# A change to a kernel

A Trainium2 kernel in Tile for eight cores. Each change is traced through the code before it is run; then its result is given, and at the end why.

## The inputs

From the reference program:

~~~python
kernel_name = 'mk_prb_d1_jaxref_r4_d8c6cd'
~~~

The reference program's inputs, by name, type and shape, before any split over the cores:

~~~text
L0_attn_x: bfloat16 [8, 1024, 256]
L0_attn_in_proj_w: bfloat16 [1160, 256]
L0_attn_conv_w: bfloat16 [640, 4]
L0_attn_conv_b: bfloat16 [640]
L0_attn_dt_bias: bfloat16 [8]
L0_attn_lambda_base: bfloat16 [8, 32]
L0_attn_theta_base: bfloat16 [8, 32]
L0_attn_theta_w1: bfloat16 [256, 48]
L0_attn_theta_w2: bfloat16 [48, 256]
L0_attn_viscosity_eta: bfloat16 [8, 32]
L0_attn_D: bfloat16 [8]
L0_attn_norm_w: bfloat16 [512]
L0_attn_out_proj_w: bfloat16 [256, 512]
L0_ffn_router_w: bfloat16 [256, 8]
L0_ffn_router_b: bfloat16 [8]
L0_ffn_expert_w: bfloat16 [8, 256, 256]
L0_ffn_expert_b: bfloat16 [8, 256]
~~~

## The kernel

This version passes the check below. Lines that stand in the diff are not repeated here, as marked.

~~~python
from contextlib import ExitStack
import concourse.tile as tile
from concourse import mybir
BF = mybir.dt.bfloat16
F32 = mybir.dt.float32
ACT = mybir.ActivationFunctionType
ALU = mybir.AluOpType
AX = mybir.AxisListType
PI = 3.14159265
TWO_PI = 6.283185
INV_2PI = 1.0 / 6.283185307179586
MAGIC = 12582912.0
LIM = 85.0
CORES = ("core_a", "core_b", "hbm")
def input_shard_spec():
    return {"L0_attn_x": (CORES, None, None)}
def bc(ap, axis, n):
    u = ap.unsqueeze(axis)
    shape = list(u.shape)
    shape[axis] = n
    return u.to_broadcast(shape)
def kernel(tc, ins, outs):
    nc = tc.nc
    out = outs[0]
    V, S, G, T, Y = nc.vector, nc.scalar, nc.gpsimd, nc.tensor, nc.sync
    x_d = ins["L0_attn_x"]
    win_d = ins["L0_attn_in_proj_w"]
    cw_d = ins["L0_attn_conv_w"]
    cb_d = ins["L0_attn_conv_b"]
# ... lines 30 to 35 stand in the diff
        wpa = early.enter_context(tc.sbuf_pool(name="worka", bufs=2))
        pp = es.enter_context(tc.psum_pool(name="ps", bufs=8))
        dp = es.enter_context(tc.tile_pool(name="dram", bufs=1, space=tile.bass.MemoryType.DRAM))
        es.enter_context(nc.allow_non_contiguous_dma(reason="small parameter loads"))
        es.enter_context(nc.allow_low_precision(reason="bf16 operands"))
        def C(name, shape, dt=BF):
            return cp.tile(shape, dt, name=name)
        def A(name, shape, dt=BF, tag=None):
            return ap_.tile(shape, dt, name=name, tag=tag or name)
        def ps(shape, dt=F32):
            full = pp.tile([128, 512] if dt == F32 else [128, 1024], dt, name="psb", tag="psb")
            n = 1
            for s in shape[1:]:
                n *= s
            ap = full[: shape[0], :n]
            if len(shape) == 3:
                ap = ap.rearrange("p (a b) -> p a b", a=shape[1])
            elif len(shape) == 4:
                ap = ap.rearrange("p (a b c) -> p a b c", a=shape[1], b=shape[2])
# ... lines 55 to 138 stand in the diff
                V.bn_stats(st[:, n], x_sb[:, n])
# ... lines 140 to 152 stand in the diff
                    T.transpose(p0[:, kk, n * 128 : n * 128 + 128], x_sb[:, 4 * hf + n, kk * 128 : kk * 128 + 128], ident[:])
            S.copy(xT[:, :, 512 * hf : 512 * hf + 512], p0)
        wdtT = A("wdtT", [128, 2, 8])
# ... lines 156 to 176 stand in the diff
        V.tensor_copy(dhl[:, 0], dtf)
        V.tensor_tensor(dhl[:, 1], dtf, dhl[:, 0], ALU.subtract)
        pdt = ps([128, 128], BF)
        T.transpose(pdt, dhl[:].rearrange("p a b -> p (a b)"), ident[:])
        dtT = A("dtT", [128, 128])
# ... lines 182 to 247 stand in the diff
        def bcproj(hf):
            sl = slice(512 * hf, 512 * hf + 512)
            p = ps([128, 512])
            for i, (k, kk) in enumerate([(k, kk) for k in range(4) for kk in range(2)]):
                T.matmul(p, wbT[:, kk, k], xnT[:, kk, 1 + k + 512 * hf : 513 + k + 512 * hf], start=i == 0, stop=i == 7)
            S.activation(bcs[:, sl], p, ACT.Silu, bias=cbbc[:])
# ... lines 254 to 290 stand in the diff
            for kk in range(2):
# ... lines 292 to 303 stand in the diff
                T.matmul(p, wzxT[:, kk, i * 512 + c * 128 : i * 512 + c * 128 + 128], xnT[:, kk, 4 + 512 * hf : 516 + 512 * hf], start=kk == 0, stop=kk == 1)
            return p
        def xproj(hf):
            for c in range(4):
                S.copy(xin[:, c, 4 + 512 * hf : 516 + 512 * hf], proj(1, hf, c))
        def zproj(hf):
            for c in range(4):
                S.activation(zs[:, c, 512 * hf : 512 * hf + 512], proj(0, hf, c), ACT.Silu)
        def conv(n):
            p = ps([128, 512])
            T.matmul(p, ones[0:1, :], cbx[:], start=True, stop=False, skip_group_check=True)
# ... lines 315 to 363 stand in the diff
            for e in range(8):
# ... lines 365 to 394 stand in the diff
            for dd in range(2):
                T.transpose(p[:, c, dd * 128 : dd * 128 + 128], wo[:, dd, c * 128 : c * 128 + 128], ident[:])
        for c in range(4):
            V.tensor_scalar(woT[:, c], p[:, c], nw[:, c : c + 1], None, ALU.mult)
# ... lines 399 to 477 stand in the diff
~~~

## The check

Each version is built for the chip and then run in the instruction-level simulator with its race detector on. The run must end, and the outputs must be finite and agree with the reference within bounds. A version can fail by a data race, a semaphore race, a deadlock, NaN or inf, wrong values, a read of memory that it has not written, or a refusal by the build. The simulator fills memory that was never written with NaN and refuses most reads of bytes that still belong to an earlier tile. Tile gives a tile its slot at its first write; tiles of one tag take their slots in the order in which the code first writes them, while other ready work may be reordered; a deadlock over slots is found when the kernel is built. The race detector takes semaphore waits and drains, with what follows from them, as order. Queue order serves between TensorE's matmuls and transposes, except in the row-tile case below; on another engine it does not order a compute instruction's write after an earlier compute instruction's read, whatever the distance. It also counts as data races, when nothing orders them, two engines on one PSUM bank and 32-partition quadrant, reads included; two matmuls from different row tiles of one tiling mode into one bank and quadrant; and two Pool instructions in which different Q7 cores both read or both write the same 16 partitions, the cores being counted from each operand's start partition. A wait on an engine's compute instruction covers its earlier compute instructions. Most reads of SBUF or PSUM bytes last written under another tensor's name are refused, padding included.

## Change 1, to the kernel above

~~~diff
--- before.py
+++ after.py
@@ -30,6 +30,8 @@
     with ExitStack() as es:
         cp = es.enter_context(tc.sbuf_pool(name="const", bufs=1))
         wpc = es.enter_context(tc.sbuf_pool(name="workc", bufs=2))
+        xpool = es.enter_context(tc.sbuf_pool(name="xpool", bufs=2))
+        es.enter_context(tc.manual_schedule())
         early = ExitStack()
         es.callback(early.close)
         ap_ = early.enter_context(tc.sbuf_pool(name="early", bufs=1))
@@ -55,84 +57,79 @@
             return ap
         x_sb = C("x_sb", [128, 8, 256])
         xv = x_d[0].rearrange("(n p) d -> p n d", p=128)
+        xn = A("xn", [128, 8, 256], tag="xn_dg")
+        xT = A("xT", [128, 2, 1024], tag="xT_wzxT")
+        t1a = A("t1a", [49, 1024])
+        wbk = A("wbk", [128, 4, 256], tag="wbk_bcs")
+        wbT = A("wbT", [128, 2, 4, 128], tag="wbT_wo")
+        wzx = A("wzx", [128, 8, 256])
+        xin = A("xin", [128, 4, 1028])
+        wdt = A("wdt", [8, 256])
+        w1 = A("w1", [128, 2, 48])
+        w2a = A("w2a", [49, 256])
+        wbc = A("wbc", [128, 256])
+        cwall = A("cwall", [128, 5, 4])
+        etlb = A("etlb", [128, 2, 2])
+        cbbc = A("cbbc", [128, 1])
+        dtb = A("dtb", [128, 8])
+        rw = A("rw", [128, 2, 8])
+        rbb = A("rbb", [128, 8])
+        db = A("db", [128, 8])
+        cbx = A("cbx", [1, 512])
+        nw = A("nw", [128, 4])
+        ew = C("ew", [128, 2, 8, 256])
+        eb = C("eb", [8, 256])
+        ident = C("ident", [128, 128])
+        ones = C("ones", [128, 128])
+        negh = C("negh", [128, 8], F32)
+        mask = C("mask", [128, 128])
+        dmat = C("dmat", [128, 2, 2, 2, 128])
+        ud = C("ud", [128, 2, 2, 2, 1024])
+        S.preload_act_table_set("natural_log_exp_and_others")
         Y.dma_start(x_sb[:, 0:4], xv[:, 0:4])
         S.dma_start(x_sb[:, 4:8], xv[:, 4:8])
-        wdt = A("wdt", [8, 256])
         Y.dma_start(wdt[:], win_d[1152:1160])
-        dtb = A("dtb", [128, 8])
-        G.dma_start(dtb[:], ins["L0_attn_dt_bias"][:].partition_broadcast(128))
-        rw = A("rw", [128, 2, 8])
+        S.dma_start(cwall[:], cw_d.rearrange("(c p) k -> p c k", p=128))
+        Y.dma_start(wbc[:], win_d[1024:1152])
+        Y.dma_start(w1[:], ins["L0_attn_theta_w1"].rearrange("(c p) e -> p c e", p=128))
         S.dma_start(rw[:], ins["L0_ffn_router_w"].rearrange("(c p) e -> p c e", p=128))
-        w1 = A("w1", [128, 2, 48])
-        Y.dma_start(w1[:], ins["L0_attn_theta_w1"].rearrange("(c p) e -> p c e", p=128))
-        w2a = A("w2a", [49, 256])
         Y.dma_start(w2a[:48], ins["L0_attn_theta_w2"][:, :])
         S.dma_start(w2a[48:49], ins["L0_attn_theta_base"].rearrange("h k -> (h k)").unsqueeze(0))
-        wbc = A("wbc", [128, 256])
-        Y.dma_start(wbc[:], win_d[1024:1152])
-        cwall = A("cwall", [128, 5, 4])
-        S.dma_start(cwall[:], cw_d.rearrange("(c p) k -> p c k", p=128))
-        etlb = A("etlb", [128, 2, 2])
-        G.dma_start(etlb[:, 0], ins["L0_attn_viscosity_eta"].rearrange("(c j) k -> (j k) c", j=4))
-        G.dma_start(etlb[:, 1], ins["L0_attn_lambda_base"].rearrange("(c j) k -> (j k) c", j=4))
-        cbbc = A("cbbc", [128, 1])
+        S.dma_start(etlb[:, 0], ins["L0_attn_viscosity_eta"].rearrange("(c j) k -> (j k) c", j=4))
+        S.dma_start(etlb[:, 1], ins["L0_attn_lambda_base"].rearrange("(c j) k -> (j k) c", j=4))
+        Y.dma_start(wzx[:, 4:8], win_d[512:1024].rearrange("(c p) d -> p c d", p=128))
+        Y.dma_start(cbx[:], cb_d[0:512].unsqueeze(0))
+        Y.dma_start(wzx[:, 0:4], win_d[0:512].rearrange("(c p) d -> p c d", p=128))
+        for kk in range(2):
+            Y.dma_start(ew[:, kk], ins["L0_ffn_expert_w"][:, kk * 128 : kk * 128 + 128].rearrange("e p d -> p e d"))
+        Y.dma_start(eb[:], ins["L0_ffn_expert_b"][:, :])
+        Y.dma_start(nw[:], ins["L0_attn_norm_w"].rearrange("(c p) -> p c", p=128))
+        G.memset(negh[:], -0.5)
+        G.memset(ident[:], 1.0)
+        G.affine_select(ident[:], ident[:], [[-1, 128]], ALU.is_equal, 0.0, base=0, channel_multiplier=1)
+        G.dma_start(dtb[:], ins["L0_attn_dt_bias"][:].partition_broadcast(128))
+        G.dma_start(rbb[:], ins["L0_ffn_router_b"][:].partition_broadcast(128))
+        G.dma_start(db[:], ins["L0_attn_D"][:].partition_broadcast(128))
         for g in range(2):
             for r in range(2):
                 q = g * 2 + r
                 G.dma_start(cbbc[32 * q : 32 * q + 32], cb_d[512 + 64 * g : 576 + 64 * g].rearrange("(k r) -> k r", r=2)[:, r : r + 1])
-        rbb = A("rbb", [128, 8])
-        G.dma_start(rbb[:], ins["L0_ffn_router_b"][:].partition_broadcast(128))
-        db = A("db", [128, 8])
-        G.dma_start(db[:], ins["L0_attn_D"][:].partition_broadcast(128))
-        wzx = A("wzx", [128, 8, 256])
-        Y.dma_start(wzx[:, 4:8], win_d[512:1024].rearrange("(c p) d -> p c d", p=128))
-        cbx = A("cbx", [1, 512])
-        Y.dma_start(cbx[:], cb_d[0:512].unsqueeze(0))
-        ew = C("ew", [128, 2, 8, 256])
-        for kk in range(2):
-            Y.dma_start(ew[:, kk], ins["L0_ffn_expert_w"][:, kk * 128 : kk * 128 + 128].rearrange("e p d -> p e d"))
-        eb = C("eb", [8, 256])
-        Y.dma_start(eb[:], ins["L0_ffn_expert_b"][:, :])
-        Y.dma_start(wzx[:, 0:4], win_d[0:512].rearrange("(c p) d -> p c d", p=128))
-        wo = A("wo", [128, 2, 512])
-        Y.dma_start(wo[:], ins["L0_attn_out_proj_w"].rearrange("(c p) e -> p c e", p=128))
-        nw = A("nw", [128, 4])
-        Y.dma_start(nw[:], ins["L0_attn_norm_w"].rearrange("(c p) -> p c", p=128))
-        ident = C("ident", [128, 128])
-        V.memset(ident[:], 1.0)
-        G.affine_select(ident[:], ident[:], [[-1, 128]], ALU.is_equal, 0.0, base=0, channel_multiplier=1)
-        ones = C("ones", [128, 128])
         V.memset(ones[:], 1.0)
-        negh = C("negh", [128, 8], F32)
-        V.memset(negh[:], -0.5)
         one8 = A("one8", [128, 8], F32)
         V.memset(one8[:], 1.0)
-        on512 = A("on512", [128, 512])
-        V.memset(on512[:], 1.0)
         lim = A("lim", [128, 128])
         V.memset(lim[:], LIM)
         hpi = A("hpi", [128, 1], F32)
         V.memset(hpi[:], PI / 2)
         wei = A("wei", [128, 8], F32)
-        G.iota(wei[:], [[-1, 8]], base=8, channel_multiplier=0, allow_small_or_imprecise_dtypes=True)
-        sel = A("sel", [128, 8, 2, 4, 32])
-        selb = wpa.tile([128, 8, 2, 4, 32], BF, name="selb", tag="xe")
-        V.memset(sel[:], 1.0)
-        V.memset(selb[:], 1.0)
-        pat = [[-8, 8], [-4, 2], [-1, 4], [0, 32]]
-        G.affine_select(sel[:], sel[:], pat, ALU.is_equal, 0.0, base=0, channel_multiplier=1)
-        G.affine_select(selb[:], selb[:], pat, ALU.is_equal, 0.0, base=-64, channel_multiplier=1)
-        V.tensor_tensor(sel[:], sel[:], selb[:], ALU.add)
-        mask = C("mask", [128, 128])
-        V.memset(mask[:], 1.0)
-        G.affine_select(mask[:], mask[:], [[1, 128]], ALU.is_ge, 0.0, base=0, channel_multiplier=-1)
+        xnT = C("xnT", [128, 2, 1028])
+        V.memset(xnT[:, :, 0:4], 0.0)
+        V.memset(xin[:, :, 0:4], 0.0)
+        id2 = A("id2", [128, 64])
+        sel = A("sel", [128, 64, 32])
         st = A("st", [128, 8, 6], F32)
         mv = A("mv", [128, 8, 2], F32)
         rstd = A("rstd", [128, 8], F32)
-        xn = A("xn", [128, 8, 256], tag="xn_dg")
-        xT = A("xT", [128, 2, 1024], tag="xT_wzxT")
-        xnT = C("xnT", [128, 2, 1028])
-        V.memset(xnT[:, :, 0:4], 0.0)
         for hf in range(2):
             sl = slice(4 * hf, 4 * hf + 4)
             for n in range(4 * hf, 4 * hf + 4):
@@ -140,13 +137,11 @@
                 V.bn_aggr(mv[:, n], st[:, n])
             V.tensor_scalar(rstd[:, sl], mv[:, sl, 1], 1e-5, None, ALU.add)
             G.tensor_tensor(rstd[:, sl], rstd[:, sl], negh[:, 0:4], ALU.pow)
+        V.tensor_tensor(id2[:], ident[:, 0:64], ident[:, 64:128], ALU.add)
+        S.copy(sel[:], bc(id2[:], 2, 32))
+        for hf in range(2):
             for n in range(4 * hf, 4 * hf + 4):
                 V.tensor_scalar(xn[:, n], x_sb[:, n], mv[:, n, 0:1], rstd[:, n : n + 1], ALU.subtract, ALU.mult)
-            p1 = ps([128, 2, 512], BF)
-            for kk in range(2):
-                for n in range(4):
-                    T.transpose(p1[:, kk, n * 128 : n * 128 + 128], xn[:, 4 * hf + n, kk * 128 : kk * 128 + 128], ident[:])
-            V.tensor_copy(xnT[:, :, 4 + 512 * hf : 516 + 512 * hf], p1)
             p0 = ps([128, 2, 512], BF)
             for kk in range(2):
                 for n in range(4):
@@ -156,21 +151,46 @@
         pw = ps([128, 2, 8], BF)
         for kk in range(2):
             T.transpose(pw[:, kk], wdt[:, kk * 128 : kk * 128 + 128], ident[:8, :8])
-        V.tensor_copy(wdtT[:], pw)
+        for hf in range(2):
+            p1 = ps([128, 2, 512], BF)
+            for kk in range(2):
+                for n in range(4):
+                    T.transpose(p1[:, kk, n * 128 : n * 128 + 128], xn[:, 4 * hf + n, kk * 128 : kk * 128 + 128], ident[:])
+            V.tensor_copy(xnT[:, :, 4 + 512 * hf : 516 + 512 * hf], p1)
+            if hf == 0:
+                V.tensor_copy(wdtT[:], pw)
+        G.iota(wei[:], [[-1, 8]], base=8, channel_multiplier=0, allow_small_or_imprecise_dtypes=True)
+        G.memset(t1a[:], 1.0)
+        G.memset(mask[:], 1.0)
+        G.affine_select(mask[:], mask[:], [[1, 128]], ALU.is_ge, 0.0, base=0, channel_multiplier=-1)
         pr = ps([128, 8, 16])
         for n in range(8):
             for kk in range(2):
                 T.matmul(pr[:, n, 8:16], xnT[:, kk, 4 + n * 128 : 132 + n * 128], wdtT[:, kk], start=kk == 0, stop=kk == 1)
-        for n in range(8):
-            for kk in range(2):
-                T.matmul(pr[:, n, 0:8], xT[:, kk, n * 128 : n * 128 + 128], rw[:, kk], start=kk == 0, stop=kk == 1)
+        pt1 = []
+        for hf in range(2):
+            p = ps([48, 512])
+            for kk in range(2):
+                T.matmul(p, w1[:, kk], xnT[:, kk, 4 + 512 * hf : 516 + 512 * hf], start=kk == 0, stop=kk == 1)
+            pt1.append(p)
         da = A("da", [128, 8, 8], F32)
         dab = A("dab", [128, 8, 8], F32)
-        dt = C("dt", [128, 8, 8], F32)
+        dt = A("dt", [128, 8, 8], F32)
         V.tensor_tensor(da[:], pr[:, :, 8:16], bc(dtb[:], 1, 8), ALU.add)
         V.scalar_tensor_tensor(dab[:], da[:], -1.0, da[:], ALU.mult, ALU.max)
         S.activation(dab[:], dab[:], ACT.Exp, scale=-1.0)
         S.activation(dab[:], dab[:], ACT.Ln, bias=one8[:, 0:1])
+        S.preload_act_table_set("silu_and_others")
+        for hf in range(2):
+            S.activation(t1a[:48, 512 * hf : 512 * hf + 512], pt1[hf], ACT.Tanh)
+        for n in range(8):
+            for kk in range(2):
+                T.matmul(pr[:, n, 0:8], xT[:, kk, n * 128 : n * 128 + 128], rw[:, kk], start=kk == 0, stop=kk == 1)
+        pcs = ps([128, 8])
+        for kk in range(2):
+            T.matmul(pcs, ones[:], rw[:, kk], start=kk == 0, stop=kk == 1)
+        for k in range(4):
+            V.tensor_scalar(wbk[:, k], wbc[:], cwall[:, 4, k : k + 1], None, ALU.mult)
         V.scalar_tensor_tensor(dt[:], da[:], 0.0, dab[:], ALU.max, ALU.add)
         dhl = A("dhl", [128, 2, 64])
         dtf = dt[:].rearrange("p n h -> p (n h)")
@@ -182,66 +202,98 @@
         V.tensor_copy(dtT[:], pdt)
         etl = A("etl", [128, 2, 2], F32)
         V.tensor_copy(etl[:], etlb[:])
-        t1a = A("t1a", [49, 1024])
-        V.memset(t1a[:], 1.0)
-        for hf in range(2):
-            p = ps([48, 512])
-            for kk in range(2):
-                T.matmul(p, w1[:, kk], xnT[:, kk, 4 + 512 * hf : 516 + 512 * hf], start=kk == 0, stop=kk == 1)
-            S.activation(t1a[:48, 512 * hf : 512 * hf + 512], p, ACT.Tanh)
+        pwb = ps([128, 2, 4, 128], BF)
+        for kk in range(2):
+            for k in range(4):
+                T.transpose(pwb[:, kk, k], wbk[:, k, kk * 128 : kk * 128 + 128], ident[:])
+        lg = A("lg", [128, 8, 8], F32)
+        l2 = A("l2", [128, 8, 8], F32)
+        l3 = A("l3", [128, 8, 8], F32)
+        lm = A("lm", [128, 8], F32)
+        gate = A("gate", [128, 8], F32)
+        oh = A("oh", [128, 8, 8])
+        cs = A("cs", [128, 8], F32)
+        ohT = C("ohT", [8, 1024])
+        ohd = dp.tile([8, 8, 128], BF, name="ohd")
+        def router1():
+            V.tensor_copy(cs[:], pcs)
+            V.tensor_tensor(l2[:], bc(cs[:], 1, 8), bc(mv[:, :, 0], 2, 8), ALU.mult)
+            V.tensor_tensor(lg[:], pr[:, :, 0:8], l2[:], ALU.subtract)
+            V.tensor_tensor(lg[:], lg[:], bc(rstd[:], 2, 8), ALU.mult)
+            V.tensor_tensor(lg[:], lg[:], bc(rbb[:], 1, 8), ALU.add)
+            V.tensor_reduce(lm[:], lg[:], AX.X, ALU.max)
+            V.tensor_tensor(lg[:], lg[:], bc(lm[:], 2, 8), ALU.subtract)
+            V.scalar_tensor_tensor(l3[:], lg[:], 0.0, bc(wei[:], 1, 8), ALU.is_ge, ALU.mult)
+            V.tensor_reduce(lm[:], l3[:], AX.X, ALU.max)
+            V.tensor_tensor(l3[:], l3[:], bc(lm[:], 2, 8), ALU.is_equal)
+        def router2():
+            V.tensor_reduce(gate[:], l2[:], AX.X, ALU.add)
+            V.reciprocal(gate[:], gate[:])
+            V.tensor_tensor(oh[:], l3[:], bc(gate[:], 2, 8), ALU.mult)
+            poh = ps([8, 1024], BF)
+            for n in range(8):
+                T.transpose(poh[:, n * 128 : n * 128 + 128], oh[:, n], ident[:])
+            V.tensor_copy(ohT[:], poh)
+            Y.dma_start(ohd[:].rearrange("n e t -> e n t"), ohT[:].rearrange("e (n t) -> e n t", n=8))
         eu = A("eu", [128, 2, 1024])
         ev = A("ev", [128, 2, 1024])
         co = A("co", [128, 2, 1024])
         si = A("si", [128, 2, 1024])
         ldt = A("ldt", [128, 2, 1024], F32)
         plast = A("plast", [128, 2], F32)
-        def theta(hf):
+        FD = C("FD", [128, 2, 8], F32)
+        class Th:
+            pass
+        def theta_a(hf):
+            ths = []
             for h in range(2):
+                th = Th()
                 sl = slice(512 * hf, 512 * hf + 512)
-                p = ps([128, 512])
-                T.matmul(p, w2a[:, h * 128 : h * 128 + 128], t1a[:, sl], start=True, stop=True)
+                th.p = ps([128, 512])
+                T.matmul(th.p, w2a[:, h * 128 : h * 128 + 128], t1a[:, sl], start=True, stop=True)
                 q = ps([128, 4, 128])
                 for n in range(4):
-                    T.matmul(q[:, n], sel[:, 4 * hf + n, h].rearrange("p j k -> p (j k)"), dtT[:], start=True, stop=True)
-                q = q.rearrange("p n t -> p (n t)")
-                thc = wpa.tile([128, 512], F32, name="thc", tag="thc")
-                thd = wpa.tile([128, 512], F32, name="thd", tag="thd")
-                V.tensor_scalar(thc[:], p, PI / 2, -PI / 2, ALU.min, ALU.max)
-                S.activation(ldt[:, h, sl], thc[:], ACT.Square)
-                V.scalar_tensor_tensor(thd[:], thc[:], INV_2PI, q, ALU.mult, ALU.mult)
-                ph = wpa.tile([128, 512], F32, name="ph", tag="ph")
+                    i = 8 * (4 * hf + n) + 4 * h
+                    T.matmul(q[:, n], sel[:, i : i + 4].rearrange("p j k -> p (j k)"), dtT[:], start=True, stop=True)
+                th.q = q.rearrange("p n t -> p (n t)")
+                th.dtr = wpa.tile([128, 512], F32, name="dtr", tag="dtr", bufs=4)
+                th.thc = wpa.tile([128, 512], F32, name="thc", tag="thc", bufs=3)
+                th.thd = wpa.tile([128, 512], F32, name="thd", tag="thd", bufs=3)
+                th.ph = th.thc
+                V.tensor_scalar(th.thc[:], th.p, PI / 2, -PI / 2, ALU.min, ALU.max)
+                S.activation(ldt[:, h, sl], th.thc[:], ACT.Square)
+                S.copy(th.dtr[:], th.q)
+                G.tensor_scalar(ldt[:, h, sl], ldt[:, h, sl], etl[:, 0, h : h + 1], etl[:, 1, h : h + 1], ALU.mult, ALU.add)
+                G.tensor_tensor(ldt[:, h, sl], ldt[:, h, sl], th.dtr[:], ALU.mult)
+                V.scalar_tensor_tensor(th.thd[:], th.thc[:], INV_2PI, th.q, ALU.mult, ALU.mult)
+                ths.append(th)
+            for h in range(2):
+                th = ths[h]
                 init = 0.0 if hf == 0 else plast[:, h : h + 1]
-                V.tensor_tensor_scan(ph[:], on512[:], thd[:], init, ALU.mult, ALU.add)
+                V.tensor_tensor_scan(th.ph[:], bc(one8[:, 0], 1, 512), th.thd[:], init, ALU.mult, ALU.add)
                 if hf == 0:
-                    V.tensor_copy(plast[:, h : h + 1], ph[:, 511:512])
-                G.tensor_scalar(ldt[:, h, sl], ldt[:, h, sl], etl[:, 0, h : h + 1], etl[:, 1, h : h + 1], ALU.mult, ALU.add)
-                V.tensor_tensor(ldt[:, h, sl], ldt[:, h, sl], q, ALU.mult)
+                    V.tensor_copy(plast[:, h : h + 1], th.ph[:, 511:512])
+                V.tensor_scalar(th.thd[:], th.ph[:], MAGIC, MAGIC, ALU.add, ALU.subtract)
+                G.tensor_tensor(th.ph[:], th.ph[:], th.thd[:], ALU.subtract)
                 for n in range(4):
                     tl = slice(512 * hf + 128 * n, 512 * hf + 128 * n + 128)
                     V.tensor_tensor_scan(ldt[:, h, tl], ldt[:, h, tl], lim[:], 0.0, ALU.add, ALU.min)
-                V.tensor_scalar(thd[:], ph[:], MAGIC, MAGIC, ALU.add, ALU.subtract)
-                V.tensor_tensor(ph[:], ph[:], thd[:], ALU.subtract)
-                S.activation(si[:, h, sl], ph[:], ACT.Sin, scale=TWO_PI)
-                S.activation(thd[:], ph[:], ACT.Abs)
-                S.activation(co[:, h, sl], thd[:], ACT.Sin, scale=-TWO_PI, bias=hpi[:])
-            return sl
-        def exps(hf):
+            return ths
+        def theta_sin(hf, ths):
+            sl = slice(512 * hf, 512 * hf + 512)
+            for h in range(2):
+                th = ths[h]
+                S.activation(si[:, h, sl], th.ph[:], ACT.Sin, scale=TWO_PI)
+                S.activation(th.thd[:], th.ph[:], ACT.Abs)
+                S.activation(co[:, h, sl], th.thd[:], ACT.Sin, scale=-TWO_PI, bias=hpi[:])
+        def theta_exp(hf, ths):
             sl = slice(512 * hf, 512 * hf + 512)
             S.activation(eu[:, :, sl], ldt[:, :, sl], ACT.Exp, scale=-1.0)
             S.activation(ev[:, :, sl], ldt[:, :, sl], ACT.Exp)
-        wbk = A("wbk", [128, 4, 256], tag="wbk_bcs")
-        for k in range(4):
-            V.tensor_scalar(wbk[:, k], wbc[:], cwall[:, 4, k : k + 1], None, ALU.mult)
-        wbT = A("wbT", [128, 2, 4, 128])
-        p = ps([128, 2, 4, 128], BF)
-        for kk in range(2):
-            for k in range(4):
-                T.transpose(p[:, kk, k], wbk[:, k, kk * 128 : kk * 128 + 128], ident[:])
-        for kk in range(2):
-            S.copy(
-                wbT[:, kk].rearrange("p t (g r k) -> p (t g) r k", g=2, r=2),
-                p[:, kk].rearrange("p t (g k r) -> p (t g) r k", g=2, r=2),
-            )
+            a, b = (1, 5) if hf == 0 else (5, 8)
+            S.activation(FD[:, :, a:b], ldt[:].rearrange("p h (n t) -> p h n t", t=128)[:, :, a - 1 : b - 1, 127], ACT.Exp, scale=-1.0)
+            for h in range(2):
+                G.tensor_tensor(ev[:, h, sl], ev[:, h, sl], ths[h].dtr[:], ALU.mult)
         bcs = A("bcs", [128, 1024], tag="wbk_bcs")
         bcd = dp.tile([2, 4, 32, 512], BF, name="bcd")
         rep = A("rep", [128, 4, 1024])
@@ -254,37 +306,33 @@
             Y.dma_start(bcd[hf].rearrange("q k t -> (q k) t"), bcs[:, sl])
             for j in range(4):
                 Y.dma_start(rep[32 * j : 32 * j + 32, :, sl], bcd[hf].rearrange("q k t -> k q t"))
-        ud = C("ud", [128, 2, 2, 2, 1024])
-        G.memset(ud[:], 0.0)
         vv = C("vv", [128, 2, 2, 1024])
         uu = C("uu", [128, 2, 2, 1024])
-        FD = C("FD", [128, 2, 8], F32)
-        def uv(hf):
+        def uv(hf, g):
             sl = slice(512 * hf, 512 * hf + 512)
             def W(nm):
-                return wpa.tile([128, 2, 512], BF, name=nm, tag=nm, bufs=2 if nm == "ta" else 1)
+                return wpa.tile([128, 2, 512], BF, name=nm, tag=nm, bufs=1)
             def rp(q):
                 return bc(rep[:, q, sl], 1, 2)
-            esu, esv = W("esu"), W("esv")
-            ecu, ecv = eu[:, :, sl], ev[:, :, sl]
-            V.tensor_tensor(esu[:], ecu, si[:, :, sl], ALU.mult)
-            V.tensor_tensor(ecu, ecu, co[:, :, sl], ALU.mult)
-            V.tensor_tensor(esv[:], ecv, si[:, :, sl], ALU.mult)
-            V.tensor_tensor(ecv, ecv, co[:, :, sl], ALU.mult)
-            esu, esv = esu[:], esv[:]
+            e, tr = (ev, "es") if g else (eu, "es")
+            es_ = W(tr)
+            ec = e[:, :, sl]
+            V.tensor_tensor(es_[:], ec, si[:, :, sl], ALU.mult)
+            V.tensor_tensor(ec, ec, co[:, :, sl], ALU.mult)
+            es_ = es_[:]
             Br, Bi, Cr, Ci = rp(0), rp(1), rp(2), rp(3)
-            for dst, a, b, c, d, op in (
-                (uu[:, 0], Cr, ecu, Ci, esu, ALU.subtract),
-                (uu[:, 1], Cr, esu, Ci, ecu, ALU.add),
-                (vv[:, 0], Br, ecv, Bi, esv, ALU.add),
-                (vv[:, 1], Br, esv, Bi, ecv, ALU.subtract),
-            ):
+            if g == 0:
+                todo = ((uu[:, 0], Cr, ec, Ci, es_, ALU.subtract), (uu[:, 1], Cr, es_, Ci, ec, ALU.add))
+            else:
+                todo = ((vv[:, 0], Br, ec, Bi, es_, ALU.add), (vv[:, 1], Br, es_, Bi, ec, ALU.subtract))
+            for dst, a, b, c, d, op in todo:
                 ta, tb = W("ta"), W("tb")
                 V.tensor_tensor(ta[:], b, a, ALU.mult)
                 V.tensor_tensor(tb[:], d, c, ALU.mult)
                 V.tensor_tensor(dst[:, :, sl], ta[:], tb[:], op)
-            for j in range(4):
-                Y.dma_start(ud[32 * j : 32 * j + 32, :, :, j % 2, sl].rearrange("p a b t -> p (a b) t"), uu[32 * j : 32 * j + 32, :, :, sl].rearrange("p a b t -> p (a b) t"))
+            if g == 0:
+                for j in range(4):
+                    Y.dma_start(ud[32 * j : 32 * j + 32, :, :, j % 2, sl].rearrange("p a b t -> p (a b) t"), uu[32 * j : 32 * j + 32, :, :, sl].rearrange("p a b t -> p (a b) t"))
         wzxT = A("wzxT", [128, 2, 1024], tag="xT_wzxT")
         def wz_t(i):
             p = ps([128, 2, 512], BF)
@@ -292,12 +340,8 @@
                 for c in range(4):
                     T.transpose(p[:, kk, c * 128 : c * 128 + 128], wzx[:, 4 * i + c, kk * 128 : kk * 128 + 128], ident[:])
             S.copy(wzxT[:, :, 512 * i : 512 * i + 512], p)
-        xin = A("xin", [128, 4, 1028])
-        G.memset(xin[:, :, 0:4], 0.0)
-        dg = A("dg", [128, 4, 4, 128], tag="xn_dg")
         zs = C("zs", [128, 4, 1024])
-        xd = C("xd", [128, 8, 512])
-        xD = C("xD", [128, 8, 512])
+        xs = C("xs", [128, 8, 512])
         def proj(i, hf, c):
             p = ps([128, 512])
             for kk in range(2):
@@ -315,49 +359,19 @@
             for c in range(4):
                 for k in range(4):
                     T.matmul(p[:, c * 128 : c * 128 + 128], xin[:, c, 1 + k + n * 128 : 129 + k + n * 128], dg[:, c, k], start=False, stop=c == 3 and k == 3, skip_group_check=True)
-            xs = wpa.tile([128, 512], BF, name="xs", tag="xs", bufs=2)
-            S.activation(xs[:], p, ACT.Silu)
-            x3 = xs[:].rearrange("p (h e) -> p h e", h=8)
-            G.tensor_tensor(xd[:, n].rearrange("p (h e) -> p h e", h=8), x3, bc(dt[:, n], 2, 64), ALU.mult)
-            G.tensor_tensor(xD[:, n].rearrange("p (h e) -> p h e", h=8), x3, bc(db[:], 2, 64), ALU.mult)
-        lg = A("lg", [128, 8, 8], F32)
-        l2 = A("l2", [128, 8, 8], F32)
-        lm = A("lm", [128, 8], F32)
-        gate = A("gate", [128, 8], F32)
-        oh = A("oh", [128, 8, 8])
-        cs = A("cs", [128, 8], F32)
-        ohT = C("ohT", [8, 1024])
-        ohd = dp.tile([8, 8, 128], BF, name="ohd")
-        def router():
-            pcs = ps([128, 8])
-            for kk in range(2):
-                T.matmul(pcs, ones[:], rw[:, kk], start=kk == 0, stop=kk == 1)
-            V.tensor_copy(cs[:], pcs)
-            V.tensor_tensor(l2[:], bc(cs[:], 1, 8), bc(mv[:, :, 0], 2, 8), ALU.mult)
-            V.tensor_tensor(lg[:], pr[:, :, 0:8], l2[:], ALU.subtract)
-            V.tensor_tensor(lg[:], lg[:], bc(rstd[:], 2, 8), ALU.mult)
-            V.tensor_tensor(lg[:], lg[:], bc(rbb[:], 1, 8), ALU.add)
-            V.tensor_reduce(lm[:], lg[:], AX.X, ALU.max)
-            V.tensor_tensor(lg[:], lg[:], bc(lm[:], 2, 8), ALU.subtract)
-            S.activation(l2[:], lg[:], ACT.Exp)
-            V.tensor_reduce(gate[:], l2[:], AX.X, ALU.add)
-            V.reciprocal(gate[:], gate[:])
-            V.scalar_tensor_tensor(l2[:], lg[:], 0.0, bc(wei[:], 1, 8), ALU.is_ge, ALU.mult)
-            V.tensor_reduce(lm[:], l2[:], AX.X, ALU.max)
-            V.tensor_tensor(l2[:], l2[:], bc(lm[:], 2, 8), ALU.is_equal)
-            V.tensor_tensor(oh[:], l2[:], bc(gate[:], 2, 8), ALU.mult)
-            poh = ps([8, 1024], BF)
-            for n in range(8):
-                T.transpose(poh[:, n * 128 : n * 128 + 128], oh[:, n], ident[:])
-            V.tensor_copy(ohT[:], poh)
-            Y.dma_start(ohd[:].rearrange("n e t -> e n t"), ohT[:].rearrange("e (n t) -> e n t", n=8))
+            S.activation(xs[:, n], p, ACT.Silu)
         t0 = C("t0", [128, 8, 256], F32)
-        def moe(n):
-            o = wpa.tile([128, 8, 128], BF, name="ohb", tag="ohb", bufs=2)
-            Y.dma_start(o[:].rearrange("p e t -> p (e t)"), ohd[n].rearrange("e t -> (e t)").partition_broadcast(128))
-            xe = wpa.tile([128, 2, 8, 128], BF, name="xe", tag="xe", bufs=2)
-            for kk in range(2):
-                (G if n % 4 else V).tensor_tensor(xe[:, kk], bc(xnT[:, kk, 4 + n * 128 : 132 + n * 128], 1, 8), o[:], ALU.mult)
+        ohbs = {}
+        def ohb_load(m):
+            o = xpool.tile([128, 2, 8, 128], BF, name="ohb", tag="ohb")
+            Y.dma_start(o[:].rearrange("p n e t -> p (n e t)"), ohd[2 * m : 2 * m + 2].rearrange("n e t -> (n e t)").partition_broadcast(128))
+            ohbs[2 * m], ohbs[2 * m + 1] = o[:, 0], o[:, 1]
+        def moe_xe(n, E):
+            xe = xpool.tile([128, 2, 8, 128], BF, name="xe", tag="xe")
+            for kk in range(2):
+                E.tensor_tensor(xe[:, kk], bc(xnT[:, kk, 4 + n * 128 : 132 + n * 128], 1, 8), ohbs[n], ALU.mult)
+            return xe
+        def moe_mm(n, xe):
             pm = ps([128, 256])
             T.matmul(pm, ident[:], x_sb[:, n], start=True, stop=False)
             T.matmul(pm, ohT[:, n * 128 : n * 128 + 128], eb[:], start=False, stop=False)
@@ -365,30 +379,55 @@
                 for kk in range(2):
                     T.matmul(pm, xe[:, kk, e], ew[:, kk, e], start=False, stop=e == 7 and kk == 1)
             S.copy(t0[:, n], pm)
-        with tc.manual_schedule(engines={mybir.EngineType.Activation}):
-            theta(0)
-            bcproj(0)
-            bcproj(1)
-            theta(1)
-            wz_t(1)
-            xproj(0)
-            exps(0)
-            exps(1)
-            S.activation(FD[:, :, 1:8], ldt[:].rearrange("p h (n t) -> p h n t", t=128)[:, :, 0:7, 127], ACT.Exp, scale=-1.0)
-            router()
-            xproj(1)
-            uv(0)
-            for c in range(4):
-                for k in range(4):
-                    V.tensor_scalar(dg[:, c, k], ident[:], cwall[:, c, k : k + 1], None, ALU.mult)
-            wz_t(0)
-            for n in range(8):
-                conv(n)
-            uv(1)
-            for hf in range(2):
-                zproj(hf)
-            for n in range(8):
-                moe(n)
+        th0 = theta_a(0)
+        for kk in range(2):
+            S.copy(
+                wbT[:, kk].rearrange("p t (g r k) -> p (t g) r k", g=2, r=2),
+                pwb[:, kk].rearrange("p t (g k r) -> p (t g) r k", g=2, r=2),
+            )
+        bcproj(0)
+        bcproj(1)
+        wo = A("wo", [128, 2, 512], tag="wbT_wo")
+        Y.dma_start(wo[:], ins["L0_attn_out_proj_w"].rearrange("(c p) e -> p c e", p=128))
+        router1()
+        theta_sin(0, th0)
+        th1 = theta_a(1)
+        dg = A("dg", [128, 4, 4, 128], tag="xn_dg")
+        G.tensor_tensor(dg[:].rearrange("p c k t -> p (c k) t"), bc(ident[:], 1, 16), bc(cwall[:, 0:4].rearrange("p c k -> p (c k)"), 2, 128), ALU.mult)
+        for j in range(2):
+            for h in range(2):
+                G.tensor_tensor(dmat[:, j, h], bc(ident[:], 1, 2), bc(db[:, 4 * h + 2 * j : 4 * h + 2 * j + 2], 2, 128), ALU.mult)
+        wz_t(1)
+        theta_exp(0, th0)
+        S.activation(l2[:], lg[:], ACT.Exp)
+        xproj(0)
+        xproj(1)
+        router2()
+        theta_sin(1, th1)
+        theta_exp(1, th1)
+        G.memset(ud[:], 0.0)
+        uv(0, 0)
+        wz_t(0)
+        conv(0)
+        conv(1)
+        ohb_load(0)
+        ohb_load(1)
+        uv(0, 1)
+        xes = {}
+        xes[0] = moe_xe(0, G)
+        xes[1] = moe_xe(1, G)
+        uv(1, 0)
+        for n in range(2, 5):
+            conv(n)
+        zproj(0)
+        moe_mm(0, xes[0])
+        for n in range(5, 8):
+            conv(n)
+        zproj(1)
+        moe_mm(1, xes[1])
+        uv(1, 1)
+        ohb_load(2)
+        ohb_load(3)
         woT = C("woT", [128, 4, 256])
         p = ps([128, 4, 256], BF)
         for c in range(4):
@@ -399,79 +438,123 @@
         early.close()
         lp = es.enter_context(tc.sbuf_pool(name="late", bufs=1, reuse_waits="tile"))
         S32 = C("S32", [128, 2, 2, 64], F32)
-        V.memset(S32[:], 0.0)
         every = lp.tile([128, 8, 8, 256], BF, name="every")
-        mine = lp.tile([128, 8, 256], BF, name="mine")
+        mine = C("mine", [128, 8, 256])
         Sbd = []
         for i in range(2):
             s = C("Sbd%d" % i, [128, 2, 2, 128])
-            V.memset(s[:], 0.0)
+            G.memset(s[:], 0.0)
             Sbd.append(s)
         wp = wpc
-        with tc.collective(replica_groups=[list(range(8))], shared_outs=[every[:]], sems=8) as cc:
-            for n in range(8):
-                hf, o = n // 4, (n % 4) * 128
-                tsl = slice(n * 128, n * 128 + 128)
-                ms = wp.tile([128, 8, 128], BF, name="ms", tag="ms")
-                pj = [ps([128, 2, 256]) for _ in range(2)]
+        def m_mm(n):
+            tsl = slice(n * 128, n * 128 + 128)
+            pj = [ps([128, 2, 256]) for _ in range(2)]
+            for j in range(2):
+                T.matmul(pj[j].rearrange("p a b -> p (a b)"), ident[:], dmat[:, j].rearrange("p h a t -> p (h a t)"), start=True, stop=False, skip_group_check=True)
+            for h in range(2):
+                for ri in range(2):
+                    for j in range(2):
+                        rs = slice(64 * j, 64 * j + 64)
+                        T.matmul(pj[j][:, h], vv[rs, ri, h, tsl], ud[rs, ri, h, :, tsl], start=False, stop=h == 1 and ri == 1, tile_position=(64 * j, 0), skip_group_check=True)
+            return pj
+        def m_ev(pj):
+            ms = wp.tile([128, 8, 128], BF, name="ms", tag="ms")
+            for j in range(2):
+                V.tensor_tensor(ms[:, 4 * j : 4 * j + 4], pj[j].rearrange("p h (a t) -> p (h a) t", a=2), bc(mask[:], 1, 4), ALU.mult)
+            return ms
+        def y_mm(n, ms):
+            tsl = slice(n * 128, n * 128 + 128)
+            py = [ps([128, 2, 128]) for _ in range(2)]
+            for j in range(2):
+                for h in range(2):
+                    for i in range(2):
+                        hd = 4 * h + 2 * j + i
+                        T.matmul(py[j][64 * i : 64 * i + 64, h], xs[:, n, hd * 64 : hd * 64 + 64], ms[:, 4 * j + 2 * h + i], start=h == 0, stop=n == 0 and h == 1, skip_group_check=True)
+            if n:
                 for h in range(2):
                     for ri in range(2):
                         for j in range(2):
                             rs = slice(64 * j, 64 * j + 64)
-                            T.matmul(pj[j][:, h], vv[rs, ri, h, tsl], ud[rs, ri, h, :, tsl], start=ri == 0, stop=ri == 1, tile_position=(64 * j, 0))
-                for j in range(2):
-                    V.tensor_tensor(ms[:, 4 * j : 4 * j + 4], pj[j].rearrange("p h (a t) -> p (h a) t", a=2), bc(mask[:], 1, 4), ALU.mult)
-                py = [ps([128, 2, 128]) for _ in range(2)]
-                for j in range(2):
-                    for h in range(2):
-                        c = 2 * h + j
-                        T.matmul(py[j][:, h], xD[:, n, c * 128 : c * 128 + 128], ident[:], start=h == 0, stop=False, skip_group_check=True)
-                        for i in range(2):
-                            hd = 2 * c + i
-                            T.matmul(py[j][64 * i : 64 * i + 64, h], xd[:, n, hd * 64 : hd * 64 + 64], ms[:, 4 * j + 2 * h + i], start=False, stop=n == 0 and h == 1, skip_group_check=True)
-                if n:
-                    for h in range(2):
-                        for ri in range(2):
-                            for j in range(2):
-                                rs = slice(64 * j, 64 * j + 64)
-                                T.matmul(py[j][:, h], Sbd[n % 2][rs, ri, h], uu[rs, ri, h, tsl], start=False, stop=h == 1 and ri == 1, tile_position=(64 * j, 0), skip_group_check=True)
+                            T.matmul(py[j][:, h], Sbd[n % 2][rs, ri, h], uu[rs, ri, h, tsl], start=False, stop=h == 1 and ri == 1, tile_position=(64 * j, 0), skip_group_check=True)
+            return py
+        def v_t(n):
+            tsl = slice(n * 128, n * 128 + 128)
+            pv = ps([128, 4, 128], BF)
+            for ri in range(2):
+                for h in range(2):
+                    T.transpose(pv[:, ri * 2 + h], vv[:, ri, h, tsl], ident[:])
+            vT = wp.tile([128, 4, 128], BF, name="vT", tag="vT")
+            S.copy(vT[:], pv)
+            return vT
+        def s_mm(n, vT):
+            pd = ps([128, 2, 2, 64])
+            for ri in range(2):
+                for h in range(2):
+                    for j in range(4):
+                        hd = 4 * h + j
+                        T.matmul(pd[32 * j : 32 * j + 32, ri, h], vT[:, ri * 2 + h, 32 * j : 32 * j + 32], xs[:, n, hd * 64 : hd * 64 + 64], start=True, stop=True, tile_position=(0, 32 * j))
+            return pd
+        def s_up(n, pd):
+            if n == 0:
+                V.tensor_copy(S32[:], pd)
+            else:
+                for h in range(2):
+                    V.scalar_tensor_tensor(S32[:, :, h], S32[:, :, h], FD[:, h, n : n + 1], pd[:, :, h], ALU.mult, ALU.add)
+            Fb = bc(bc(FD[:, :, n + 1], 1, 2), 3, 64)
+            Sb = wp.tile([128, 2, 2, 64], BF, name="Sb", tag="Sb")
+            G.tensor_tensor(Sb[:], S32[:], Fb, ALU.mult)
+            for j in range(4):
+                d = Sbd[(n + 1) % 2][32 * j : 32 * j + 32, :, :, 64 * (j % 2) : 64 * (j % 2) + 64]
+                if j < 2:
+                    G.tensor_copy(d, Sb[32 * j : 32 * j + 32])
+                else:
+                    S.copy(d, Sb[32 * j : 32 * j + 32])
+        def g_ev(n, py):
+            tsl = slice(n * 128, n * 128 + 128)
+            g = wp.tile([128, 4, 128], BF, name="g", tag="g")
+            for j in range(2):
+                V.tensor_tensor(g[:, j::2], py[j], zs[:, j::2, tsl], ALU.mult)
+            g2 = wp.tile([128, 4, 128], BF, name="g2", tag="g2")
+            S.activation(g2[:], g[:], ACT.Square)
+            return g, g2
+        def o_mm(g, g2):
+            po = ps([128, 257])
+            for c in range(4):
+                T.matmul(po[:, 256:257], g2[:, c], ones[:, 0:1], start=c == 0, stop=c == 3)
+            for c in range(4):
+                T.matmul(po[:, 0:256], g[:, c], woT[:, c], start=c == 0, stop=c == 3)
+            return po
+        def rg_(po):
+            rg = wp.tile([128, 1], F32, name="rg", tag="rg")
+            V.tensor_scalar(rg[:], po[:, 256:257], 1.0 / 512, 1e-5, ALU.mult, ALU.add)
+            G.tensor_tensor(rg[:], rg[:], negh[:, 0:1], ALU.pow)
+            return rg
+        pj = m_mm(0)
+        vT = v_t(0)
+        ms = m_ev(pj)
+        pd = s_mm(0, vT)
+        pools = {2: V, 3: G, 4: V, 5: G, 6: V, 7: G}
+        with tc.collective(replica_groups=[list(range(8))], shared_outs=[every[:]], sems=8) as cc:
+            for n in range(8):
+                py = y_mm(n, ms)
                 if n < 7:
-                    pv = ps([128, 4, 128], BF)
-                    for ri in range(2):
-                        for h in range(2):
-                            T.transpose(pv[:, ri * 2 + h], vv[:, ri, h, tsl], ident[:])
-                    vT = wp.tile([128, 4, 128], BF, name="vT", tag="vT")
-                    S.copy(vT[:], pv)
-                    pd = ps([128, 2, 2, 64])
-                    for ri in range(2):
-                        for h in range(2):
-                            for j in range(4):
-                                hd = 4 * h + j
-                                T.matmul(pd[32 * j : 32 * j + 32, ri, h], vT[:, ri * 2 + h, 32 * j : 32 * j + 32], xd[:, n, hd * 64 : hd * 64 + 64], start=True, stop=True, tile_position=(0, 32 * j))
-                    if n == 0:
-                        V.tensor_copy(S32[:], pd)
-                    else:
-                        for h in range(2):
-                            V.scalar_tensor_tensor(S32[:, :, h], S32[:, :, h], FD[:, h, n : n + 1], pd[:, :, h], ALU.mult, ALU.add)
-                    Fb = bc(bc(FD[:, :, n + 1], 1, 2), 3, 64)
-                    Sb = wp.tile([128, 2, 2, 64], BF, name="Sb", tag="Sb")
-                    G.tensor_tensor(Sb[:], S32[:], Fb, ALU.mult)
-                    for j in range(4):
-                        G.tensor_copy(Sbd[(n + 1) % 2][32 * j : 32 * j + 32, :, :, 64 * (j % 2) : 64 * (j % 2) + 64], Sb[32 * j : 32 * j + 32])
-                g = wp.tile([128, 4, 128], BF, name="g", tag="g")
-                for j in range(2):
-                    V.tensor_tensor(g[:, j::2], py[j], zs[:, j::2, tsl], ALU.mult)
-                g2 = wp.tile([128, 4, 128], BF, name="g2", tag="g2")
-                S.activation(g2[:], g[:], ACT.Square)
-                po = ps([128, 257])
-                for c in range(4):
-                    T.matmul(po[:, 256:257], g2[:, c], ones[:, 0:1], start=c == 0, stop=c == 3)
-                for c in range(4):
-                    T.matmul(po[:, 0:256], g[:, c], woT[:, c], start=c == 0, stop=c == 3)
-                rg = wp.tile([128, 1], F32, name="rg", tag="rg")
-                V.tensor_scalar(rg[:], po[:, 256:257], 1.0 / 512, 1e-5, ALU.mult, ALU.add)
-                G.tensor_tensor(rg[:], rg[:], negh[:, 0:1], ALU.pow)
+                    s_up(n, pd)
+                    pj = m_mm(n + 1)
+                g, g2 = g_ev(n, py)
+                if n < 7:
+                    ms = m_ev(pj)
+                if n < 6:
+                    vT = v_t(n + 1)
+                po = o_mm(g, g2)
+                if n < 6:
+                    xes[n + 2] = moe_xe(n + 2, pools[n + 2])
+                rg = rg_(po)
+                if n < 6:
+                    pd = s_mm(n + 1, vT)
+                    moe_mm(n + 2, xes[n + 2])
                 V.scalar_tensor_tensor(mine[:, n], po[:, 0:256], rg[:], t0[:, n], ALU.mult, ALU.add)
                 inc = cc.remote_dma_broadcast_einops(every[:, n], mine[:, n], remote_sem=cc.sems[n], repeat="R p f -> S p R f")
                 cc.wait_inc(cc.sems[n], inc, acquire=[every[:, n]])
-                Y.dma_start(out[:, n * 128 : n * 128 + 128].rearrange("r p d -> p r d"), every[:, n])
+                if n:
+                    Y.dma_start(out[:, (n - 1) * 128 : n * 128].rearrange("r p d -> p r d"), every[:, n - 1])
+            Y.dma_start(out[:, 7 * 128 : 8 * 128].rearrange("r p d -> p r d"), every[:, 7])
~~~

### Trace

1. The hunks, in order:
 - Setup: `xpool` (bufs=2), and `tc.manual_schedule()` over all engines.
 - Loads: early tiles are declared up front, `etlb` moves to `S`, and `wo` is deferred.
 - Constants: `id2` and `sel` [128,64,32] replace the two affine selects. `wbT_wo` is a new shared tag.
 - Normalization, `pr`, `pt1`, `pcs`, `wbk`, `pwb`: new order.
 - Router split in two, with `l3`.
 - Theta split in three, with `dtr` (4 slots) and `thc`/`thd` (3 slots).
 - `uv(hf, g)` shares tag `es`. `ev` is multiplied by `dtr`, and `xd`/`xD` become `xs` plus `dmat`.
 - MoE: `ohb` holds two blocks per tile.
 - Late loop: software-pipelined, with part of the `Sbd` copies on `S` and the output DMA one trip later.

2. Selector. `dtf` is indexed n*8+head, and `dhl` stacks 64 high and 64 low columns, so `dtT` has rows c and 64+c. `id2[p,i]` is 1 at p=i and p=64+i. For hf=1, n=3, h=1, i=8*7+4=60, so `sel[:, 60:64]` covers heads 4..7 of block 7. For hf=0, n=0, h=0 it covers columns 0..3. The flattened width is 4*32=128, so the values agree with the removed selects.

3. The dt and D algebra. Old: `xd = xs*dt` fed both `ms` and the state, and `xD` was added by identity. New: `ev` times `dtr` scales V by dt of its own token, so both uses carry it. `theta_exp` does this multiply after both exps and before `uv(hf, 1)`. `dmat[:, j, h, a]` uses `db` index 4h+2j+a, and `ms[4j+2h+i]` meets `xs` head 4h+2j+i: the same index. The mask keeps the diagonal (t-p >= 0), so D survives. No index fault.

4. PSUM flags. Does `start=True` on the `dmat` matmul, followed by K=64 tiles, lose anything? It covers all 512 columns and 128 partitions of `pj[j]`; the rest accumulate with `start=False`. Each `pj[j]` sees only row tile 64j plus a full-array matmul, which is another tiling mode. In `y_mm`, `start=h == 0` is issued for i=0 (partitions 0..63) and i=1 (64..127). The Trainium skill on PSUM says the bits clear per bank and written quadrant, so i=1 leaves i=0's bits. At h=1 the columns are clear and are overwritten. Then `Sbd` adds. Correct.

5. `pr`: columns 8:16 are written, VectorE reads them for `da`, and TensorE then writes 0:8. Could that be a bank conflict? Both accesses are traced on one tile in one bank, so they are serialized, as are `S.copy(th.dtr[:], th.q)` and VectorE's read of `th.q`. Each start closes its group before the next one, so cleared bits cost nothing.

6. Router reuse. `l2` holds the mean term, then `S.activation(l2[:], lg[:], ACT.Exp)` rewrites it after `lg` is final; `router2` reads `l2` and `l3`. `lm` is used twice in sequence. Closed.

7. Slots of `thc`: first writes are th0 h0, h1, th1 h0, h1. The fourth needs th0 h0 free; its last reader is in `theta_sin(0, th0)`, traced earlier and fed by VectorE and GpSimd work of `theta_a(0)`. No cycle. `dtr`: four tiles in four slots. `es`, `ta`, `tb` have one slot each, every use preceding the next first write.

8. Shared tags: `wbk` is last read by `pwb` before `bcs`; `wbT` by `bcproj(1)` before the `wo` load; `xT` by `pr[:, n, 0:8]` before `wz_t(1)`; `xn` by `p1` before `dg`. Each closes.

9. `ohb`, two slots: loads 0 and 1 fill them. Load 2 reuses block pair 0-1, read by `xes[0]` and `xes[1]`. Load 3 reuses pair 2-3, which is read only in the loop, `xes[2]` at n=0 and `xes[3]` at n=1. So the sync queue stands at load 3 until GpSimd's `moe_xe(3, G)`. Is there a cycle? The later printed sync instructions are output DMAs, the first at n=1 after `xes[3]`. `xes[3]` needs `xnT` and load 1, both earlier. Nothing printed before `moe_xe(3, G)` reads a later sync result. The queue that carries the collective's ready signals and sends is not shown, so a residue stays there.

10. `xe`: slots go to 0, 1; then 2 after `moe_mm(0)`, and so on, each with its `moe_mm` in the same trip. `ohbs[n+2]` for n=5 is 7, within load 3.

11. PSUM slots, eight. At `theta_a(0)`: `pr`, `pcs`, `pwb` and four theta tiles make 7. In loop n=3: `py` 2, `pd` 1, `pj` 2, then `pv`, `po`, the next `pd` and `pm` come as `g_ev`, `m_ev`, `s_up` free five. No excess.

12. State. At n=0 `S32` is copied whole. `FD` 1:5 then 5:8 covers n+1 up to 7; column 0 is never read. `G.memset(s[:], 0.0)` and the copy to partitions 32..63 use different Q7 cores on the same bytes. The j=1 copy also reads `Sb`, written by a GpSimd `tensor_tensor` from other cores; the wait for that read covers the earlier memset. The two `S` copies write other partitions, after `Sb`.

13. Operand legality. GpSimd's new operands (`ldt`, `dtr`, `ev`, `dmat`, `dg`, `Sb` among them) are all SBUF. `th.q` reaches GpSimd through `dtr`, not directly. The SBUF/PSUM mixes on VectorE have one PSUM tensor each. The `pow` use is old.

14. SBUF in bytes, padded to 32. Const: 88448. `workc`: 5664*2=11328. `xpool`: 16384. Early: 69696. `worka`: 8192+6144+6144+6144=26624. The sum is 212480. The Trainium skill gives about 208 KiB usable, leaving a few hundred bytes. It fits, narrowly; `every` (32768) comes after `early.close()`.

15. Collective. `mine[:, n]` is a separate slice per trip, so a send is never overwritten. Output n-1 is stored after `wait_inc` for n-1 was traced with its `acquire`; block 7 is stored last. Rows (n-1)*128 to n*128 match.

16. Weighing. No certain fault was found. The riskiest new access is the load-3 write into `ohb` before its slot's readers are traced; it closes because `moe_xe(3, G)` needs nothing later on the sync queue. Residual risks are a hang through unseen collective signals and the narrow SBUF margin. A pass is forecast.

Verdict before the run: it passes the check (chance of passing: 71 in 100).

### Result

The version passed the check.

## Why change 1 passed

A near version deadlocked:

~~~text
concourse.bass_interp.DeadlockException: Deadlock detected!
Tile thc_469 (needed by I-471, InstTensorScalarPtr from kernel.py::263) is waiting for a slot of tag 'thc' (without tag= or offset=, a tile's tag is its name) of pool 'worka' (bufs=2); all of that tag's slots are held by thc_377, thc_393.
If the tiles on a line above must be live at the same time, raise bufs= for their tag or give some of them another tag.
Core 0, ins I-472, InstActivation from kernel.py::264 deadlocked waiting for instruction I-471, InstTensorScalarPtr from kernel.py::263 to complete in instruction I-472
[cut]
~~~

From that version to this one:

~~~diff
--- before.py
+++ after.py
@@ -258,6 +258,6 @@
                 th.q = q.rearrange("p n t -> p (n t)")
                 th.dtr = wpa.tile([128, 512], F32, name="dtr", tag="dtr", bufs=4)
-                th.thc = wpa.tile([128, 512], F32, name="thc", tag="thc")
-                th.thd = wpa.tile([128, 512], F32, name="thd", tag="thd")
+                th.thc = wpa.tile([128, 512], F32, name="thc", tag="thc", bufs=3)
+                th.thd = wpa.tile([128, 512], F32, name="thd", tag="thd", bufs=3)
                 th.ph = th.thc
                 V.tensor_scalar(th.thc[:], th.p, PI / 2, -PI / 2, ALU.min, ALU.max)
@@ -312,8 +312,8 @@
             sl = slice(512 * hf, 512 * hf + 512)
             def W(nm):
-                return wpa.tile([128, 2, 512], BF, name=nm, tag=nm, bufs=2 if nm == "ta" else 1)
+                return wpa.tile([128, 2, 512], BF, name=nm, tag=nm, bufs=1)
             def rp(q):
                 return bc(rep[:, q, sl], 1, 2)
-            e, tr = (ev, "esv") if g else (eu, "esu")
+            e, tr = (ev, "es") if g else (eu, "es")
             es_ = W(tr)
             ec = e[:, :, sl]
@@ -391,4 +391,5 @@
         Y.dma_start(wo[:], ins["L0_attn_out_proj_w"].rearrange("(c p) e -> p c e", p=128))
         router1()
+        theta_sin(0, th0)
         th1 = theta_a(1)
         dg = A("dg", [128, 4, 4, 128], tag="xn_dg")
@@ -397,5 +398,4 @@
             for h in range(2):
                 G.tensor_tensor(dmat[:, j, h], bc(ident[:], 1, 2), bc(db[:, 4 * h + 2 * j : 4 * h + 2 * j + 2], 2, 128), ALU.mult)
-        theta_sin(0, th0)
         wz_t(1)
         theta_exp(0, th0)
~~~

The place most likely to break was the `thc` slot in `theta_a(1)`. With `manual_schedule()` over all engines, each engine keeps the written order. Since `th.ph = th.thc`, a `thc` tile lives until `theta_sin` reads it through `Sin` and `Abs`.

The near version had two slots, held by thc_377 and thc_393, and called `theta_sin(0, th0)` after `theta_a(1)`. I-471, `V.tensor_scalar(th.thc[:], th.p, ...)`, needed a slot. I-472, the `Square` on ScalarE, waited for I-471. The activations that would free the slots stood behind I-472 on the same queue: a cycle. The message gives the wait for the slot and I-472's wait; the closing edge comes from the code, as the rest is cut.

The passing version calls `theta_sin(0, th0)` before `th1 = theta_a(1)`, so the releases precede the new `Square`s. `bufs=3` gives the third tile its own slot. Alone it would likely not suffice, because the fourth tile, of `theta_a(1)` with h=1, would meet the same cycle; the earlier call alone would likely suffice. Neither is run.

The rule, from the code and message: a slot's release must not stand, on an in-order queue, behind its waiter or behind an instruction that needs that waiter's result. The near version made no program, so nothing reached a chip.

The trace in hindsight. The forecast was right. Step 7 decided it: the fourth `thc` write waits for the first tile, whose last reader is in the earlier `theta_sin(0, th0)`. One word of step 13 is false: `ldt` and `Sb` are not new GpSimd operands, since the version before already used both there; they are in SBUF, so its conclusion stands. Step 14 recounts to 88448 + 11328 + 16384 + 69696 + 26624 = 212480, leaving a few hundred bytes of about 208 KiB. Step 16 names the `ohb` load as riskiest, while the near run shows the `thc` slot was the closer danger. Step 9's residue rests on the unprinted queue of the collective's signals; the pass settles that doubt for the build and simulator only. It also settles the narrow SBUF margin.

To carry over. When a change puts all engines under manual order and splits a stage into parts that keep tiles alive, check for each tag that, on every in-order queue, the old tiles' last readers there are written before the instruction that waits for their slot and before those that need its result; an extra slot can merely move the cycle to a later tile, as `bufs=3` alone likely would here.
